# A change to a kernel

A Trainium2 kernel in Tile for eight cores. Each change is traced through the code before it is run; then its result is given, and at the end why.

## The inputs

From the reference program:

~~~python
kernel_name = 'mk_sandwich_d1_jaxref_r8_02f88b'
~~~

The reference program's inputs, by name, type and shape, before any split over the cores:

~~~text
L0_attn_x: bfloat16 [8, 512, 128]
L0_attn_W_in: bfloat16 [128, 128]
L0_attn_W_router: bfloat16 [4, 128]
L0_attn_W_kv: bfloat16 [256, 128]
L0_attn_W_beta: bfloat16 [128, 128]
L0_attn_b_beta: bfloat16 [4, 32]
L0_attn_W_q: bfloat16 [32, 128]
L0_attn_W_out: bfloat16 [128, 32]
L0_ffn_w1_w: bfloat16 [512, 128]
L0_ffn_w1_s: bfloat16 [512]
L0_ffn_w2_w: bfloat16 [512, 128]
L0_ffn_w2_s: bfloat16 [512]
L0_ffn_h1_w: bfloat16 [512, 512]
L0_ffn_h1_s: bfloat16 [512]
L0_ffn_h2_w: bfloat16 [512, 512]
L0_ffn_h2_s: bfloat16 [512]
L0_ffn_w3_w: bfloat16 [128, 512]
L0_ffn_w3_s: bfloat16 [128]
~~~

## The kernel

This version passes the check below. Parts that the changes do not touch are left out, as marked.

~~~python
# ... lines 1 to 3 stand in the diff
from contextlib import ExitStack
from itertools import chain
dt = mybir.dt
A = mybir.AluOpType
F = mybir.ActivationFunctionType
AX = mybir.AxisListType.X
T = 512
NB = 4
NS = 32
WS = [88, 104, 104, 112, 104]
WO = [0, 88, 192, 296, 408]
NW = len(WS)
WM = max(WS)
G = 4
PC = 24
HD = 12
f32, f16, bf16 = dt.float32, dt.float16, dt.bfloat16
def input_shard_spec():
    return {"L0_attn_x": (("core_a", "core_b", "hbm"), None, None)}
def kernel(tc, ins, outs):
    nc = tc.nc
    x_in = ins["L0_attn_x"]
    g = lambda k: ins[k][:]
    V, S, PE, GP, SP = nc.vector, nc.scalar, nc.tensor, nc.gpsimd, nc.sync
    with ExitStack() as es:
        cst = es.enter_context(tc.sbuf_pool(name="cst", bufs=1))
        big = es.enter_context(tc.sbuf_pool(name="big", bufs=1))
# ... lines 31 to 35 left out
        def bank(dtype=f32, name="bank"):
            return mps.tile([128, 2048 // (4 if dtype == f32 else 2)], dtype, name=name, bufs=3 if name == "bank" else 2)
        def pbank(dtype=f32):
            return bank(dtype, "pbank")
# ... lines 40 to 44 left out
        SP.dma_start(out=xs[:, 0], in_=xsrc[:, 0])
# ... lines 46 to 53 left out
        SP.dma_start(out=miscf[:, 0:128], in_=miscd[:, 0:128])
        GP.dma_start(out=miscf[:, 128:387], in_=miscd[:, 128:387])
        ident = miscf[:, 0:128]
        iotap = miscf[:, 370:371]
        trimask = miscf[:, 371:387]
        m16 = cst.tile([128, 370], f16, name="m16")
        ident16 = m16[:, 0:128]
        tri16 = m16[:, 128:248]
        iota0 = m16[:, 248:370]
        identb = cst.tile([128, 128], bf16, name="identb")
        Mt = [big.tile([128, WM // 2, 2, 128], f16, name=f"M{h}") for h in range(2)]
        hist = big.tile([128, 128, NS], f16, name="hist")
        histT = big.tile([128, 128, NS], f16, name="histT")
        Slast = big.tile([128, NS], f16, name="Slast")
        xres = big.tile([WM, NW, 128], bf16, name="xres")
        woT = big.tile([128, 128], f32, name="woT")
        w1s = big.tile([128, 1, 512], bf16, name="w1s")
        w2s = big.tile([128, 1, 512], bf16, name="w2s")
        h1s = big.tile([128, 4, 512], bf16, name="h1s")
        h2s = big.tile([128, 4, 512], bf16, name="h2s")
        w3s = big.tile([128, 4, 128], bf16, name="w3s")
        s3b = big.tile([128, 128], bf16, name="s3b")
        wkvT = big.tile([128, NB, 64], bf16, name="wkvT")
        wbT = big.tile([128, 128], bf16, name="wbT")
        bb = big.tile([128, 128], bf16, name="bb")
        qtok = big.tile([WM, NW, NS], f32, name="qtok")
        smh = big.tile([WM, NW, NB], f32, name="smh")
        act = big.tile([WM, NW, NB], f16, name="act")
        uw16 = big.tile([WM, NW, NB], f16, name="uw16")
        xtok = big.tile([WM, NW, 128], f16, name="xtok")
        mine = big.tile([WM, NW, 128], bf16, name="mine")
        halfm = big.tile([128, 4], f32, name="halfm")
# ... lines 86 to 97 stand in the diff
        sv = {}
        def rsqrt(pool, var, P, n, nm, eps=1e-5):
            v = pool.tile([128, n], f32, name=nm + "v")
            r = pool.tile([128, n], f32, name=nm + "r")
            V.tensor_scalar(v[0:P], var, eps, None, op0=A.add)
            sv["pow"] = GP.tensor_tensor(r[0:P], v[0:P], neghalf[0:P, 0:n], op=A.pow)
            return r
        wk = es.enter_context(tc.sbuf_pool(name="wk", bufs=2))
        wk1 = es.enter_context(tc.sbuf_pool(name="wk1", bufs=1))
        rot = {
            nm: [wk1.tile([128, NS], f16, name=f"{nm}{k}") for k in range(4)] for nm in ("U", "dZ", "th", "ct")
        }
        pst = es.enter_context(tc.sbuf_pool(name="pst", bufs=1))
        es2 = es.enter_context(ExitStack())
        stp = es2.enter_context(tc.sbuf_pool(name="stp", bufs=2))
        pes = es.enter_context(ExitStack())
        pro = pes.enter_context(tc.sbuf_pool(name="pro", bufs=1))
        wnat = pro.tile([128, 5, 128], bf16, name="wnat")
        SP.dma_start(out=wnat[:, 0], in_=g("L0_attn_W_in")[:, :])
        SP.dma_start(out=wnat[0:32, 4], in_=g("L0_attn_W_q")[:, :])
        SP.dma_start(out=wnat[32:36, 4], in_=g("L0_attn_W_router")[:, :])
        SP.dma_start(out=xs[:, 1:4], in_=xsrc[:, 1:4])
        SP.dma_start(out=wnat[:, 1:3], in_=g("L0_attn_W_kv").rearrange("(a p) d -> p a d", p=128))
        SP.dma_start(out=wnat[:, 3], in_=g("L0_attn_W_beta")[:, :])
        SP.dma_start(out=bb[:], in_=g("L0_attn_b_beta").rearrange("n i -> (n i)").partition_broadcast(128))
        wout = pro.tile([128, 32], bf16, name="wout")
        SP.dma_start(out=wout[:], in_=g("L0_attn_W_out")[:, :])
        st = pro.tile([128, 4, 6], f32, name="st")
        mv = pro.tile([128, 4, 2], f32, name="mv")
        xh = pro.tile([128, 4, 128], f32, name="xh")
        xhT = pro.tile([128, 512], f32, name="xhT")
        th0 = xh[:].rearrange("p c d -> p (c d)")
        xp = pro.tile([128, 560], f32, name="xp")
        winT = pro.tile([128, 128], f32, name="winT")
        wrq = pro.tile([128, 36], f32, name="wrq")
        lg = pro.tile([WM, NW, 4], f32, name="lg")
        mx = pro.tile([WM, NW], f32, name="mx")
        sm = pro.tile([WM, NW, 4], f32, name="sm")
        sms = pro.tile([WM, NW], f32, name="sms")
        cmp = pro.tile([WM, NW, 4, 4], f32, name="cmp")
        eq = pro.tile([WM, NW, 4, 4], f32, name="eq")
        rk = pro.tile([WM, NW, 4], f32, name="rk")
        uw = pro.tile([WM, NW, 4], f32, name="uw")
        def moments(c0, c1):
            for c in range(c0, c1):
                V.bn_stats(st[:, c], xs[:, c])
# ... lines 144 to 152 stand in the diff
            r = slice(c0 * 128, c1 * 128)
            pxt = bank()
            for c in range(c0, c1):
                PE.transpose(pxt[:, c * 128 : (c + 1) * 128], xh[:, c], ident)
            yield
            S.copy(xhT[:, r], pxt[:, r])
            yield
            pxp = bank()
            for c in range(c0, c1):
                rc = slice(c * 128, c * 128 + 128)
                PE.matmul(pxp[:, rc], winT[:], xhT[:, rc], start=True, stop=True)
                yield
            S.activation(th0[:, r], pxp[:, r], F.Tanh, scale=0.5)
            yield
            V.scalar_tensor_tensor(xp[:, r], th0[:, r], 1.0, pxp[:, r], op0=A.add, op1=A.mult)
            yield
        def route(w0, w1):
            n_ = w1 - w0
            ws = slice(w0, w1)
            plq = bank()
            for w in range(w0, w1):
                PE.matmul(
                    plq[0:WM, w * 36 : w * 36 + 36], xp[:, WO[w] : WO[w] + WM], wrq[:], start=True, stop=True
                )
            yield
# ... lines 178 to 206 stand in the diff
            PE.transpose(pxk[0:WM, 0:128], xp[:, WO[w] : WO[w] + WM], ident)
            S.copy(xtok[:, w], pxk[0:WM, 0:128])
        win = {}
        def prep(w):
            W = WS[w]
            WG = W + 1
            d = {}
            win[w] = d
            pcb = pbank()
            pc = pcb[:, 480:484]
            PE.matmul(pc[0:W], tri16[0:W, 0:W], act[0:W, w], start=True, stop=True)
            for n in range(4):
                PE.matmul(
                    pcb[:, n * W : (n + 1) * W],
                    act[0:W, w, n : n + 1].to_broadcast([W, 128]),
                    tri16[0:W, 0:W],
                    start=True,
                    stop=True,
                )
            yield
            posA = wk.tile([WM, 4], f32, name="posA")
            V.tensor_tensor(posA[0:W], pc[0:W], act[0:W, w], op=A.mult)
            pcv = pcb[:, 0 : 4 * W].rearrange("p (n t) -> p n t", n=4)
            cm = wk.tile([1, 1], f32, name="cm")
            ci = wk.tile([1, 1], dt.int32, name="ci")
            V.tensor_reduce(cm[:], pcv[0:1, :, W - 1], axis=AX, op=A.max)
            Gm = wk1.tile([WM, 4, WM + 2], f16, name="Gm")
# ... lines 234 to 236 left out
            pos = wk.tile([128, 4 * WM], f16, name="pos", bufs=1)
# ... lines 238 to 243 left out
            px = pbank()
            for n in range(4):
                PE.matmul(px[:, n * W : n * W + W], xtok[0:W, w], Gm[0:W, n, 1:WG], start=True, stop=True)
            pw = px[:, 480:488].rearrange("p (z n) -> p z n", z=2)
# ... lines 248 to 257 left out
            xc = wk1.tile([128, 4 * WM], f16, name="xc")
            S.copy(xc[:, 0 : 2 * W], px[:, 0 : 2 * W])
            oh = wk.tile([128, 4, WM], f16, name="oh", bufs=3)
# ... lines 261 to 263 left out
            wc = wk.tile([WM, 2, 4], f32, name="wc")
# ... lines 265 to 267 left out
            pk = pbank()
# ... lines 269 to 278 left out
            wb = wk1.tile([WM, 2, 4, 32], f32, name="wb")
# ... lines 280 to 284 left out
            kv = pk[0:W, 0:256].rearrange("p (n k j) -> p n k j", n=4, k=2)
            ksq = wk1.tile([WM, 4, 32], f32, name="ksq")
            S.activation(ksq[0:W], kv[:, :, 0], F.Square)
            yield
            ss = wk.tile([WM, 4], f32, name="ss")
            V.tensor_reduce(ss[0:W], ksq[0:W], axis=AX, op=A.add)
            nrm = wk.tile([WM, 4], f32, name="nrm")
            GP.tensor_tensor(nrm[0:W], ss[0:W], halfm[0:W], op=A.pow)
            yield
            zb = wk1.tile([WM, 128], f32, name="zb")
            V.tensor_tensor(zb[0:W], pk[0:W, 256:384], bb[0:W], op=A.add)
            yield
            tA = wk1.tile([WM, 4, 2, 32], f16, name="tA")
            tB = wk1.tile([WM, 4, 2, 32], f16, name="tB")
            S.activation(zb[0:W], zb[0:W], F.Tanh, scale=0.5)
            yield
            z4 = zb[0:W].rearrange("p (n i) -> p n i", n=4)
            V.tensor_scalar(zb[0:W], zb[0:W], 0.5, 0.5, op0=A.mult, op1=A.add)
            S.mul(tB[0:W, :, 0], kv[:, :, 1], -1.0)
            yield
            V.tensor_tensor(tA[0:W, :, 0], z4, wb[0:W, 1], op=A.mult)
            yield
            V.tensor_tensor(tA[0:W, :, 1], z4, tA[0:W, :, 0], op=A.subtract)
            SP.dma_start(
                out=scrA[w][:].rearrange("n p q i -> p n (q i)"), in_=tA[0:W].rearrange("p n q i -> p n (q i)")
            )
            yield
            V.tensor_scalar(nrm[0:W], nrm[0:W], 1e-6, None, op0=A.add)
            yield
# ... lines 314 to 325 stand in the diff
            PE.transpose(ptk[:, 0:W], kn[0:W].rearrange("p n i -> p (n i)"), ident16[0:W, 0:W])
            ptw = pbank()
            PE.transpose(ptw[:, 0:W], wb[0:W, 0].rearrange("p n i -> p (n i)"), ident[0:W, 0:W])
            yield
            kncol = wk.tile([128, WM], f16, name="kncol")
            wkcol = wk.tile([128, WM], f16, name="wkcol")
            okcol = wk.tile([128, WM], f16, name="okcol")
            wcol = wk.tile([128, WM], f32, name="wcol")
            omw = wk.tile([128, WM], f32, name="omw")
            S.mul(kncol[:, 0:W], ptk[:, 0:W], -1.0)
            S.copy(wcol[:, 0:W], ptw[:, 0:W])
            yield
            V.memset(wkcol[:, 0:1], 0.0)
            V.tensor_tensor(wkcol[:, 1:W], kncol[:, 1:W], wcol[:, 0 : W - 1], op=A.mult)
            GP.tensor_tensor(okcol[:, 0:W], kncol[:, 0:W], wkcol[:, 0:W], op=A.subtract)
            GP.tensor_scalar(omw[:, 0:W], wcol[:, 0:W], -1.0, 1.0, op0=A.mult, op1=A.add)
            d.update(kncol=kncol, wkcol=wkcol, okcol=okcol, wcol=wcol, omw=omw)
            d["bcb"] = wk.tile([128, WM, 2, NS], f16, name="bcb")
            d["KV"] = wk.tile([128, WM, NS], f16, name="KV")
            d["mc"] = {}
            d["ready"] = True
            yield
            for n in range(4):
                V.tensor_scalar(oh[:, n, 0:W], pos[:, n * W : n * W + W], iotap, None, op0=A.is_equal)
                yield
        def fetchb(w, a, b):
            SP.dma_start(
                out=win[w]["bcb"][:, a:b].rearrange("p t q i -> p (t q i)"),
                in_=scrA[w][:, a:b].rearrange("n t q i -> n (t q i)").unsqueeze(1).to_broadcast([4, 32, (b - a) * 64]),
            )
        def fetch(w, a, b):
            d = win[w]
            H = WS[w] // 2
# ... lines 359 to 365 stand in the diff
        def build(w, a, b):
            d = win[w]
            L = b - a
            H = WS[w] // 2
            half = int(a >= H)
            stg = d["stg", half][:, a - half * H : b - half * H]
            mc = stp.tile([128, PC, 2, NS], f16, name="mc")
            d["mc"][a] = mc
            h = (L + 1) // 2
            for lo, hi in ((0, h), (h, L)):
                cb = lambda c: c[:, a + lo : a + hi].unsqueeze(2).to_broadcast([128, hi - lo, NS])
                GP.tensor_tensor(d["KV"][:, a + lo : a + hi], stg[:, lo:hi, 0], cb(d["kncol"]), op=A.mult)
                yield
                GP.tensor_tensor(mc[:, lo:hi, 1], stg[:, lo:hi, 1], cb(d["wkcol"]), op=A.mult)
# ... lines 380 to 403 stand in the diff
        def spread(w, a, b):
            H = WS[w] // 2
            h = 0 if a < H else 1
            mc = win[w]["mc"][a]
            for n in range(4):
                sl = slice(32 * n, 32 * n + 32)
                SP.dma_start(out=Mt[h][sl, a - h * H : b - h * H, :, sl], in_=mc[sl, 0 : b - a])
        def pieces(w, half):
            W = WS[w]
            lo, hi = (0, W // 2) if half == 0 else (W // 2, W)
            return [(a, min(a + PC, hi)) for a in range(lo, hi, PC)]
        def step(w, s, last):
            d = win[w]
            W = WS[w]
            H = W // 2
            M = Mt[0][:, s] if s < H else Mt[1][:, s - H]
            bcb = d["bcb"]
# ... lines 421 to 438 stand in the diff
            if s < W - 1:
                V.tensor_tensor(ct, th, bcb[:, s + 1, 0], op=A.mult)
            if s == 0:
                S.copy(hist[:, 0], prev)
            dst = hist[:, s + 1]
            V.scalar_tensor_tensor(dst, th, d["wcol"][:, s : s + 1], U, op0=A.mult, op1=A.add)
            if last:
                V.scalar_tensor_tensor(Slast[:], th, d["wcol"][:, s : s + 1], U, op0=A.mult, op1=A.add)
            sv.update(S2=prev, S1=dst, th=th, dZ=dZ, ct=ct)
        def busy(n, pd):
            for _ in range(n):
                PE.matmul(pd, ident16, ident16.unsqueeze(1).to_broadcast([128, 4, 128]), start=True, stop=True)
        def hbank():
            return hps.tile([128, 4, NB, NS], f32, name="ph", bufs=2)[:].rearrange("p j n i -> p (j n i)")
        def flush(w, a, b):
            SP.dma_start(out=hd[w % 2][a:b].rearrange("q p i -> p q i"), in_=hist[:, a:b])
        def stats(src, P):
            st_ = wk.tile([128, 6], f32, name="lnst")
            mv_ = wk.tile([128, 2], f32, name="lnmv")
            V.bn_stats(st_[0:P], src)
# ... lines 459 to 461 left out
            return mv_[0:P, 0:1], rsqrt(wk, mv_[0:P, 1:2], P, 1, "ln")[0:P]
# ... lines 463 to 476 left out
        def readout(w, sq):
            W = WS[w]
            oh = win[w]["oh"]
# ... lines 480 to 528 left out
        def readout_last(w, sq):
            W = WS[w]
            oh = win[w]["oh"]
            prod = prods(WM)
            hi = histT[:].rearrange("p x i -> p (x i)").rearrange("p (i x) -> p i x", i=NS)
            for a in range(4):
                pt = pbank(f16) if a % 2 else hbank().bitcast(f16)
# ... lines 536 to 551 left out
            for q in range(8):
                ph = phs[q]
                pr = prod[q // 4][0:W, q % 4 * 4 : q % 4 * 4 + 4]
# ... lines 555 to 654 left out
        def post(w):
# ... lines 656 to 691 left out
            pf = bank()
            for kk in range(4):
                PE.matmul(
                    pf[0:W, 0:128], ha[:, kk * W : (kk + 1) * W], w3s[:, kk], start=(kk == 0), stop=(kk == 3)
                )
            yield
            yield from layernorm_add(pf[0:W, 0:128], mine[0:W, w], W, x1[0:W])
        def ffn_weights():
            for nm, t_ in (("w1", w1s), ("w2", w2s), ("h1", h1s), ("h2", h2s), ("w3", w3s)):
                SP.dma_start_transpose(out=t_[:], in_=g(f"L0_ffn_{nm}_w")[:, :])
        def scales_load():
            sc = prods(128)[0].rearrange("p a b c -> p (a b c)").bitcast(bf16).rearrange("p (k o) -> p k o", k=4)
            for k, nm in enumerate(("w1", "w2", "h1", "h2")):
                SP.dma_start(out=sc[:, k], in_=g(f"L0_ffn_{nm}_s").partition_broadcast(128))
            SP.dma_start(out=s3b[:], in_=g("L0_ffn_w3_s").partition_broadcast(128))
            return sc
        def ffn_scales_gp():
            GP.tensor_scalar(sc[:, 1], sc[:, 1], 0.5, None, op0=A.mult)
            yield
            for k, t_ in enumerate((w1s, w2s)):
                for hf in range(2):
                    r = slice(hf * 256, hf * 256 + 256)
                    GP.tensor_tensor(t_[:, 0, r], t_[:, 0, r], sc[:, k, r], op=A.mult)
                    yield
# ... lines 716 to 741 stand in the diff
            if w + 1 < NW:
                W1 = WS[w + 1]
                fetch(w + 1, 0, W1 // 2)
                fetchb(w + 1, 0, W1)
# ... lines 746 to 751 stand in the diff
                GP.memset(Mt[h][:, a : min(a + 12, WM // 2)].rearrange("p a b c -> p (a b c)").bitcast(f32), 0.0)
# ... lines 753 to 766 stand in the diff
        V.tensor_copy(m16[:], miscf[:, 0:370])
        V.tensor_scalar(wrq[:], pwq[:, 0:36], 0.5, None, op0=A.mult)
        go(pj0, 3)
# ... lines 770 to 851 stand in the diff
                if s == H - 6:
                    cnt = nc.values_load(win[w]["ci"][0:1, 0:1], min_val=0, max_val=W)
            if w + 1 < NW:
                flush(w, H - H % 8, H + 1)
                hload(w, 0, H + 1)
                for p in pieces(w + 1, 0):
                    spread(w + 1, *p)
            with ExitStack() as nest:
                for s0 in range(H, W, G):
                    nest.enter_context(tc.If(cnt > s0))
                    for s in range(s0, s0 + G):
                        step(w, s, s == s0 + G - 1)
            sv.update(S1=Slast[:], S2=None)
            if w + 1 < NW:
# ... lines 866 to 871 stand in the diff
            (recv,) = cc.sems
            cc.remote_dma_broadcast_einops(
                every[:].rearrange("p r w d -> p r (w d)"),
                mine[:, w0:w1].rearrange("p w d -> p (w d)"),
                remote_sem=recv,
                repeat="R p f -> S p R f",
            )
            cc.wait_inc(recv, 16, acquire=[every[:]])
        def store(every, w0, w1):
            for w in range(w0, w1):
                SP.dma_start(
                    out=outs[0][:, WO[w] : WO[w] + WS[w]].rearrange("b p d -> p b d"),
                    in_=every[0 : WS[w], :, w - w0],
                )
        L = NW - 1
        every0 = evp.tile([WM, 8, L, 128], bf16, name="every0")
        every1 = evp.tile([WM, 8, 1, 128], bf16, name="every1")
        groups = [list(range(8))]
        tail = post(L)
        next(tail)
        with tc.collective(replica_groups=groups, shared_outs=[every0[:]], sems=1) as cc:
            for k, _ in enumerate(chain(*posts)):
                if k < 10 or k % 2:
                    next(tail, None)
# ... lines 896 to 904 left out
~~~

## The check

Each version is built for the chip and then run in the instruction-level simulator with its race detector on. The run must end, and the outputs must be finite and agree with the reference within bounds. A version can fail by a data race, a semaphore race, a deadlock, NaN or inf, wrong values, a read of memory that it has not written, or a refusal by the build. The simulator fills memory that was never written with NaN and refuses most reads of bytes that still belong to an earlier tile. Tile gives a tile its slot at its first write; tiles of one tag take their slots in the order in which the code first writes them, while other ready work may be reordered; a deadlock over slots is found when the kernel is built.

## Change 1, to the kernel above

~~~diff
--- before.py
+++ after.py
@@ -1,3 +1,4 @@
+import math
 import numpy as np
 import concourse.bass as bass
 from concourse import mybir
@@ -86,12 +87,16 @@
         neghalf = big.tile([128, 4], f32, name="neghalf")
         V.memset(halfm[:], 0.5)
         V.memset(neghalf[:], -0.5)
-        V.memset(hist[:].rearrange("p s i -> p (s i)").bitcast(f32), 0.0)
+        ebase = big.tile([128, 4], f32, name="ebase")
+        V.memset(ebase[:], math.e)
+        histf = hist[:].rearrange("p s i -> p (s i)").bitcast(f32)
+        V.memset(histf[:, 0:1536], 0.0)
         V.memset(Slast[:], 0.0)
         warm = big.tile([128, 1], f32, name="warm")
         warm2 = big.tile([128, 1], f32, name="warm2")
-        S.activation(warm2[:], halfm[:, 0:1], F.Tanh)
+        S.activation(warm2[:], halfm[:, 0:1], F.Gelu)
         GP.tensor_tensor(warm[:], halfm[:, 0:1], halfm[:, 0:1], op=A.pow)
+        GP.memset(histf[:, 1536:2048], 0.0)
         scrA = [dram.tile([NB, W, 2, NS], f16, name=f"scrA{w}") for w, W in enumerate(WS)]
         scrB = [dram.tile([NB, W, 2, NS], f16, name=f"scrB{w}") for w, W in enumerate(WS)]
         hd = [dram.tile([128, 128, NS], f16, name=f"hd{k}") for k in range(2)]
@@ -144,9 +149,9 @@
             for c in range(c0, c1):
                 V.bn_aggr(mv[:, c], st[:, c])
             return rsqrt(pro, mv[:, c0:c1, 1], 128, c1 - c0, f"rx{c0}")
-        def normalize(c0, c1, rstd):
+        def normalize(E, c0, c1, rstd):
             for c in range(c0, c1):
-                V.tensor_scalar(
+                E.tensor_scalar(
                     xh[:, c], xs[:, c], mv[:, c, 0:1], rstd[:, c - c0 : c - c0 + 1], op0=A.subtract, op1=A.mult
                 )
         def project(c0, c1):
@@ -178,29 +183,46 @@
             lq = plq[0:WM, w0 * 36 : w1 * 36].rearrange("p (w c) -> p w c", c=36)
             V.tensor_copy(lg[:, ws], lq[:, :, 32:36])
             S.copy(qtok[:, ws], lq[:, :, 0:32])
+            yield
             B4 = [WM, n_, 4]
             V.tensor_reduce(mx[:, ws], lg[:, ws], axis=AX, op=A.max)
+            yield
             V.tensor_tensor(sm[:, ws], lg[:, ws], mx[:, ws].unsqueeze(2).to_broadcast(B4), op=A.subtract)
-            S.activation(sm[:, ws], sm[:, ws], F.Exp)
-            yield
+            yield
+            for w in range(w0, w1):
+                GP.tensor_tensor(sm[:, w], ebase[0:WM], sm[:, w], op=A.pow)
+                yield
             lgm = lg[:, ws].unsqueeze(2).to_broadcast([WM, n_, 4, 4])
             lgn = lg[:, ws].unsqueeze(3).to_broadcast([WM, n_, 4, 4])
+            V.tensor_tensor(eq[:, ws], lgm, lgn, op=A.is_equal)
+            yield
             V.tensor_tensor(cmp[:, ws], lgm, lgn, op=A.is_gt)
-            V.tensor_tensor(eq[:, ws], lgm, lgn, op=A.is_equal)
+            yield
             eqf = eq[:, ws].rearrange("p c n m -> p c (n m)")
             V.tensor_tensor(eqf, eqf, trimask[0:WM].unsqueeze(1).to_broadcast([WM, n_, 16]), op=A.mult)
+            yield
             V.tensor_tensor(cmp[:, ws], cmp[:, ws], eq[:, ws], op=A.add)
+            yield
             V.tensor_reduce(rk[:, ws], cmp[:, ws], axis=AX, op=A.add)
+            yield
+            V.tensor_scalar(act[:, ws], rk[:, ws], 1.5, None, op0=A.is_lt)
+            yield
             V.tensor_reduce(sms[:, ws], sm[:, ws], axis=AX, op=A.add)
-            V.tensor_scalar(act[:, ws], rk[:, ws], 1.5, None, op0=A.is_lt)
+            yield
             V.reciprocal(sms[:, ws], sms[:, ws])
             yield
             V.tensor_tensor(sm[:, ws], sm[:, ws], sms[:, ws].unsqueeze(2).to_broadcast(B4), op=A.mult)
+            yield
             V.tensor_tensor(uw[:, ws], sm[:, ws], act[:, ws], op=A.mult)
+            yield
             V.tensor_reduce(sms[:, ws], uw[:, ws], axis=AX, op=A.add)
+            yield
             V.tensor_scalar(sms[:, ws], sms[:, ws], 1e-8, None, op0=A.add)
+            yield
             V.reciprocal(sms[:, ws], sms[:, ws])
+            yield
             V.tensor_tensor(uw16[:, ws], uw[:, ws], sms[:, ws].unsqueeze(2).to_broadcast(B4), op=A.mult)
+            yield
             V.tensor_scalar(smh[:, ws], sm[:, ws], 0.5, None, op0=A.mult)
         def tokens(w):
             pxk = bank()
@@ -314,12 +336,12 @@
             V.reciprocal(nrm[0:W], nrm[0:W])
             yield
             kn = wk.tile([WM, 4, 32], f16, name="kn")
-            sv["kn"] = V.tensor_tensor(
+            V.tensor_tensor(
                 kn[0:W], kv[:, :, 0], nrm[0:W].unsqueeze(2).to_broadcast([W, 4, 32]), op=A.mult
             )
             yield
-            (V.tensor_copy if w == 0 else S.copy)(tB[0:W, :, 1], kn[0:W])
-            sv["tB"] = SP.dma_start(
+            S.copy(tB[0:W, :, 1], kn[0:W])
+            SP.dma_start(
                 out=scrB[w][:].rearrange("n p q i -> p n (q i)"), in_=tB[0:W].rearrange("p n q i -> p n (q i)")
             )
             ptk = pbank(f16)
@@ -359,7 +381,7 @@
             half = int(a >= H)
             if ("stg", half) not in d:
                 d["stg", half] = stp.tile([128, WM // 2, 2, NS], f16, name="stg")
-            sv["fetch"] = SP.dma_start(
+            SP.dma_start(
                 out=d["stg", half][:, a - half * H : b - half * H].rearrange("p t q i -> p (t q i)"),
                 in_=scrB[w][:, a:b].rearrange("n t q i -> n (t q i)").unsqueeze(1).to_broadcast([4, 32, (b - a) * 64]),
             )
@@ -380,24 +402,18 @@
                 yield from idle(2)
                 GP.tensor_tensor(mc[:, lo:hi, 0], stg[:, lo:hi, 1], cb(d["okcol"]), op=A.mult)
                 yield from idle(2)
-        def build0(a, b):
+        def direct(E, a, b, z):
             d = win[0]
             stg = d["stg", 0]
-            V.tensor_tensor(
-                d["KV"][:, a:b],
-                stg[:, a:b, 0],
-                d["kncol"][:, a:b].unsqueeze(2).to_broadcast([128, b - a, NS]),
-                op=A.mult,
-            )
-            for E, z, c in ((V, 0, "okcol"), (GP, 1, "wkcol")):
-                for n in range(4):
-                    sl = slice(32 * n, 32 * n + 32)
-                    E.tensor_tensor(
-                        Mt[0][sl, a:b, z, sl],
-                        stg[sl, a:b, 1],
-                        d[c][sl, a:b].unsqueeze(2).to_broadcast([32, b - a, NS]),
-                        op=A.mult,
-                    )
+            for n in range(4):
+                sl = slice(32 * n, 32 * n + 32)
+                E.tensor_tensor(
+                    Mt[0][sl, a:b, z, sl],
+                    stg[sl, a:b, 1],
+                    d[("okcol", "wkcol")[z]][sl, a:b].unsqueeze(2).to_broadcast([32, b - a, NS]),
+                    op=A.mult,
+                )
+                yield
         def idle(n):
             for _ in range(n):
                 yield
@@ -421,18 +437,25 @@
             prev = sv["S1"]
             pt = rps[0]
             U, dZ, th, ct = (rot[nm][s % 4][:] for nm in ("U", "dZ", "th", "ct"))
-            PE.matmul(pt, ident16, d["KV"][:, s], start=True, stop=False)
-            if s == 0:
+            first = w == 0 and s == 0
+            if first:
+                PE.matmul(pt, ident16, d["KV"][:, s], start=True, stop=True)
+            else:
+                PE.matmul(pt, ident16, d["KV"][:, s], start=True, stop=False)
+            if first:
+                pass
+            elif s == 0:
                 dZ0 = rot["dZ"][3][:]
                 V.tensor_tensor(dZ0, prev, bcb[:, 0, 1], op=A.mult)
                 PE.matmul(pt, M[:, 0], prev, start=False, stop=False)
                 PE.matmul(pt, ident16, dZ0, start=False, stop=True)
             else:
-                PE.matmul(pt, M[:, 0], sv["S2"], start=False, stop=False)
-                PE.matmul(pt, ident16, sv["dZ"], start=False, stop=False)
+                if w or s > 1:
+                    PE.matmul(pt, M[:, 0], sv["S2"], start=False, stop=False)
+                    PE.matmul(pt, ident16, sv["dZ"], start=False, stop=False)
                 PE.matmul(pt, M[:, 1], sv["th"], start=False, stop=False)
                 PE.matmul(pt, ident16, sv["ct"], start=False, stop=True)
-            if s < W - 1:
+            if s < W - 1 and not first:
                 V.tensor_tensor(dZ, prev, bcb[:, s + 1, 1], op=A.mult)
             S.activation(th, pt, F.Tanh)
             S.activation(U, prev, F.Copy, scale=d["omw"][:, s : s + 1])
@@ -716,26 +739,23 @@
             for q in range(4):
                 GP.tensor_tensor(w3s[:, q], w3s[:, q], s3b[:], op=A.mult)
                 yield
-        def ffn_scales():
-            for k, t_ in ((2, h1s), (3, h2s)):
-                for kk in range(4):
-                    for q in range(4):
-                        r = slice(q * 128, q * 128 + 128)
-                        V.tensor_tensor(t_[:, kk, r], t_[:, kk, r], sc[:, k, r], op=A.mult)
-                        yield
-        ffn_weights()
-        sc = scales_load()
+        def ffn_scales(E, k, t_, n):
+            for kk in range(4):
+                for q in range(0, 512, n):
+                    E.tensor_tensor(t_[:, kk, q : q + n], t_[:, kk, q : q + n], sc[:, k, q : q + n], op=A.mult)
+                    yield
         posts = []
         def run(*gens):
             for g_ in gens:
                 for _ in g_:
                     pass
         def loads(w):
+            while "early" not in sv:
+                yield
             for p in pieces(w, 1):
                 yield from build(w, *p)
                 spread(w, *p)
             if w == 0:
-                posts.append(ffn_scales())
                 yield from ffn_scales_gp()
             while w + 1 < NW and not win.get(w + 1, {}).get("ready"):
                 yield
@@ -746,6 +766,8 @@
                 yield from idle(5)
                 for p in pieces(w + 1, 0):
                     yield from build(w + 1, *p)
+                if w == 0:
+                    yield from ffn_scales(GP, 3, h2s, 256)
                 fetch(w + 1, W1 // 2, W1)
         def zeros(h, n):
             for a in list(range(0, WM // 2, 12))[n]:
@@ -753,14 +775,20 @@
         def go(gen, n):
             for _ in range(n):
                 next(gen, None)
+        def pace(gen, n):
+            while next(gen, posts) is not posts:
+                go(gen, n - 1)
+                yield
+        ffn_weights()
+        sc = scales_load()
         r0 = moments(0, 1)
         V.tensor_copy(identb[:], ident)
-        zeros(0, slice(0, 1))
+        zeros(0, slice(0, 2))
         pwt = bank(bf16)
         PE.transpose(pwt[:, 0:128], wnat[:, 0], identb[:])
         S.copy(winT[:], pwt[:, 0:128])
-        normalize(0, 1, r0)
-        pj0, pj1 = project(0, 1), project(1, 4)
+        normalize(V, 0, 1, r0)
+        pj0, pj1, pj2 = project(0, 1), project(1, 2), project(2, 4)
         go(pj0, 1)
         pwq = pbank(bf16)
         PE.transpose(pwq[:, 0:36], wnat[0:36, 4], identb[0:36, 0:36])
@@ -770,82 +798,250 @@
         r1 = moments(1, 4)
         V.memset(xp[:, 512:560], 0.0)
         run(pj0)
-        normalize(1, 4, r1)
-        ro0, ro1 = route(0, 1), route(1, NW)
+        ro0, ro1, ro2 = route(0, 1), route(1, 2), route(2, NW)
         go(ro0, 1)
         tokens(0)
-        zeros(0, slice(1, 5))
-        go(pj1, 1)
-        go(ro0, 2)
-        go(pj1, 1)
-        p0 = prep(0)
-        go(p0, 1)
-        run(ro0)
-        go(p0, 3)
-        go(pj1, 3)
-        go(p0, 3)
+        go(ro0, 10)
+        zeros(0, slice(2, 4))
+        normalize(V, 1, 3, r1)
+        W = WS[0]
+        H0 = W // 2
+        WG = W + 1
+        d = win[0] = {}
+        pcb = pbank()
+        pc = pcb[:, 480:484]
+        PE.matmul(pc[0:W], tri16[0:W, 0:W], act[0:W, 0], start=True, stop=True)
+        for n in range(4):
+            PE.matmul(
+                pcb[:, n * W : (n + 1) * W],
+                act[0:W, 0, n : n + 1].to_broadcast([W, 128]),
+                tri16[0:W, 0:W],
+                start=True,
+                stop=True,
+            )
         pwu = pbank(bf16)
         for a in range(3):
             PE.transpose(pwu[:, a * 128 : (a + 1) * 128], wnat[:, 1 + a], identb[:])
+        go(pj1, 1)
+        posA = wk.tile([WM, 4], f32, name="posA")
+        V.tensor_tensor(posA[0:W], pc[0:W], act[0:W, 0], op=A.mult)
+        pos = wk.tile([128, 4 * WM], f16, name="pos", bufs=1)
+        S.copy(pos[:, 0 : 4 * W], pcb[:, 0 : 4 * W])
+        go(pj1, 1)
+        Gm = wk1.tile([WM, 4, WM + 2], f16, name="Gm")
+        px = hbank()
+        for n in range(4):
+            V.tensor_scalar(Gm[0:W, n, 0:WG], iota0[0:W, 0:WG], posA[0:W, n : n + 1], None, op0=A.is_equal)
+            PE.matmul(px[:, n * W : n * W + W], xtok[0:W, 0], Gm[0:W, n, 1:WG], start=True, stop=True)
+            go(ro0, 1)
         V.tensor_scalar(wkvT[:].rearrange("p n k -> p (n k)"), pwu[:, 0:256], 0.5, None, op0=A.mult)
+        go(ro0, 1)
         V.tensor_scalar(wbT[:], pwu[:, 256:384], 0.5, None, op0=A.mult)
-        go(p0, 2)
+        go(ro0, 1)
         go(pj1, 1)
-        go(p0, 1)
+        xc = wk1.tile([128, 4 * WM], f16, name="xc")
+        S.copy(xc[:, 0 : 2 * W], px[:, 0 : 2 * W])
+        V.tensor_copy(xc[:, 2 * W : 4 * W], px[:, 2 * W : 4 * W])
+        oh = wk.tile([128, 4, WM], f16, name="oh", bufs=3)
+        cm = wk.tile([1, 1], f32, name="cm")
+        ci = wk.tile([1, 1], dt.int32, name="ci")
+        d.update(oh=oh, ci=ci)
+        run(ro0)
+        V.tensor_reduce(cm[:], pcb[0:1, 0 : 4 * W].rearrange("p (n t) -> p n t", n=4)[:, :, W - 1], axis=AX, op=A.max)
+        normalize(V, 3, 4, r1[:, 2:3])
+        V.tensor_copy(ci[:], cm[:])
+        pk = pbank()
+        for n in range(4):
+            PE.matmul(pk[0:W, n * 64 : n * 64 + 64], xc[:, n * W : n * W + W], wkvT[:, n], start=True, stop=True)
+        for n in range(4):
+            PE.matmul(
+                pk[0:W, 256 + n * 32 : 288 + n * 32],
+                xc[:, n * W : n * W + W],
+                wbT[:, n * 32 : n * 32 + 32],
+                start=True,
+                stop=True,
+            )
+        pw = px[:, 480:488].rearrange("p (z n) -> p z n", z=2)
+        for n in range(4):
+            for z in range(2):
+                PE.matmul(
+                    pw[0:W, z, n : n + 1],
+                    Gm[0:W, n, 1 - z : 1 - z + W],
+                    uw16[0:W, 0, n : n + 1],
+                    start=True,
+                    stop=True,
+                )
+        go(pj1, 1)
+        kv = pk[0:W, 0:256].rearrange("p (n k j) -> p n k j", n=4, k=2)
+        ksq = wk1.tile([WM, 4, 32], f32, name="ksq")
+        S.activation(ksq[0:W], kv[:, :, 0], F.Square)
+        ss = wk.tile([WM, 4], f32, name="ss")
+        V.tensor_reduce(ss[0:W], ksq[0:W], axis=AX, op=A.add)
+        nrm = wk.tile([WM, 4], f32, name="nrm")
+        GP.tensor_tensor(nrm[0:W], ss[0:W], halfm[0:W], op=A.pow)
+        zb = wk1.tile([WM, 128], f32, name="zb")
+        V.tensor_tensor(zb[0:W], pk[0:W, 256:384], bb[0:W], op=A.add)
+        S.activation(zb[0:W], zb[0:W], F.Tanh, scale=0.5)
         run(pj1)
-        go(p0, 2)
-        go(p0, 2)
+        wc = wk.tile([WM, 2, 4], f32, name="wc")
+        V.tensor_copy(wc[0:W], pw[0:W])
         go(ro1, 1)
-        for w in range(1, NW):
-            tokens(w)
-        go(p0, 3)
+        tA = wk1.tile([WM, 4, 2, 32], f16, name="tA")
+        tB = wk1.tile([WM, 4, 2, 32], f16, name="tB")
+        S.mul(tB[0:W, :, 0], kv[:, :, 1], -1.0)
+        wb = wk1.tile([WM, 2, 4, 32], f32, name="wb")
+        V.tensor_copy(
+            wb[0:W].rearrange("p z n i -> p (z n) i"),
+            wc[0:W].rearrange("p z n -> p (z n)").unsqueeze(2).to_broadcast([W, 8, 32]),
+        )
+        z4 = zb[0:W].rearrange("p (n i) -> p n i", n=4)
+        V.tensor_scalar(zb[0:W], zb[0:W], 0.5, 0.5, op0=A.mult, op1=A.add)
+        ptw = pbank()
+        PE.transpose(ptw[:, 0:W], wb[0:W, 0].rearrange("p n i -> p (n i)"), ident[0:W, 0:W])
+        V.tensor_tensor(tA[0:W, :, 0], z4, wb[0:W, 1], op=A.mult)
         go(ro1, 1)
-        S.activation(warm[0:WM], sm[:, NW - 1, 0:1], F.Gelu)
-        go(p0, 4)
-        wo4 = pro.tile([128, 4, 32], bf16, name="wo4")
-        zeros(1, slice(0, 1))
-        go(p0, 2)
-        H0 = WS[0] // 2
-        first = [(0, 8), (8, H0 - PC), (H0 - PC, H0)]
-        fetchb(0, *first[0])
-        fetch(0, *first[0])
-        for p in first[1:]:
-            fetch(0, *p)
-            fetchb(0, *p)
-        fetch(0, H0, WS[0])
-        fetchb(0, H0, WS[0])
-        run(p0)
-        zeros(1, slice(1, 3))
-        run(ro1)
-        V.tensor_copy(wo4[:], wout[:].unsqueeze(1).to_broadcast([128, 4, 32]))
-        pwo = bank(bf16)
-        PE.transpose(pwo[:, 0:128], wo4[:].rearrange("p a b -> p (a b)"), identb[:])
-        V.tensor_copy(woT[:], pwo[:, 0:128])
-        V.memset(mine[:].rearrange("p w d -> p (w d)"), 0.0)
-        build0(0, 3)
-        build0(3, 8)
-        for p in first[1:]:
-            run(build(0, *p))
-            spread(0, *p)
-        zeros(1, slice(3, 5))
-        for w in range(NW):
-            SP.dma_start(out=xres[0 : WS[w], w], in_=x_in[0, WO[w] : WO[w] + WS[w]])
-        pes.close()
+        V.tensor_tensor(tA[0:W, :, 1], z4, tA[0:W, :, 0], op=A.subtract)
+        SP.dma_start(
+            out=scrA[0][:].rearrange("n p q i -> p n (q i)"), in_=tA[0:W].rearrange("p n q i -> p n (q i)")
+        )
+        wcol = wk.tile([128, WM], f32, name="wcol")
+        omw = wk.tile([128, WM], f32, name="omw")
+        S.copy(wcol[:, 0:W], ptw[:, 0:W])
+        V.tensor_scalar(nrm[0:W], nrm[0:W], 1e-6, None, op0=A.add)
+        go(ro1, 1)
+        V.reciprocal(nrm[0:W], nrm[0:W])
+        go(ro1, 1)
+        kn = wk.tile([WM, 4, 32], f16, name="kn")
+        V.tensor_tensor(kn[0:W], kv[:, :, 0], nrm[0:W].unsqueeze(2).to_broadcast([W, 4, 32]), op=A.mult)
+        V.tensor_copy(tB[0:W, :, 1], kn[0:W])
+        SP.dma_start(
+            out=scrB[0][:].rearrange("n p q i -> p n (q i)"), in_=tB[0:W].rearrange("p n q i -> p n (q i)")
+        )
+        GP.tensor_scalar(omw[:, 0:W], wcol[:, 0:W], -1.0, 1.0, op0=A.mult, op1=A.add)
+        go(ro1, 1)
+        kncol = wk.tile([128, WM], f16, name="kncol")
+        wkcol = wk.tile([128, WM], f16, name="wkcol")
+        okcol = wk.tile([128, WM], f16, name="okcol")
+        d.update(kncol=kncol, wkcol=wkcol, okcol=okcol, wcol=wcol, omw=omw, mc={})
+        d["bcb"] = wk.tile([128, WM, 2, NS], f16, name="bcb")
+        d["KV"] = wk.tile([128, WM, NS], f16, name="KV")
+        d["stg", 0] = stp.tile([128, WM // 2, 2, NS], f16, name="stg")
+        NB0, ND = 8, 12
+        stg0 = d["stg", 0]
+        kn32 = wk.tile([128, ND], f32, name="kn32", bufs=1)
+        def rows(dst, src, a, b):
+            for t in range(a, b):
+                for n in range(4):
+                    PE.matmul(
+                        dst[32 * n : 32 * n + 32, t * 64 : t * 64 + 64],
+                        ident16[0:NB0, t : t + 1].to_broadcast([NB0, 32]),
+                        src[0:NB0, n].rearrange("p q i -> p (q i)"),
+                        start=True,
+                        stop=True,
+                    )
+        def evac(dst, src, a, b):
+            S.copy(dst[:, a:b].rearrange("p t q i -> p (t q i)"), src[:, a * 64 : b * 64])
+        pA, pB = bank(), hbank()
+        ptk = pbank(f16)
+        rows(pA, tA, 0, 4)
+        evac(d["bcb"], pA, 0, 4)
+        PE.transpose(ptk[:, 0:W], kn[0:W].rearrange("p n i -> p (n i)"), ident16[0:W, 0:W])
+        rows(pB, tB, 0, 4)
+        S.mul(kncol[:, 0:W], ptk[:, 0:W], -1.0)
+        S.mul(kn32[:], ptk[:, 0:ND], -1.0)
+        pB4 = pB.rearrange("p (t q i) -> p t q i", q=2, i=NS)
+        V.tensor_tensor(
+            d["KV"][:, 0:2],
+            pB4[:, 0:2, 0],
+            kncol[:, 0:2].unsqueeze(2).to_broadcast([128, 2, NS]),
+            op=A.mult,
+        )
+        V.memset(wkcol[:, 0:1], 0.0)
+        V.tensor_tensor(wkcol[:, 1:W], kncol[:, 1:W], wcol[:, 0 : W - 1], op=A.mult)
+        for n in range(4):
+            sl = slice(32 * n, 32 * n + 32)
+            V.tensor_tensor(
+                Mt[0][sl, 1, 1, sl], pB4[sl, 1, 1], d["wkcol"][sl, 1:2].to_broadcast([32, NS]), op=A.mult
+            )
+        evac(stg0, pB, 2, 4)
+        run(direct(GP, 2, 4, 1))
+        V.tensor_tensor(okcol[:, 0:NB0], kncol[:, 0:NB0], wkcol[:, 0:NB0], op=A.subtract)
+        mid = H0 - PC
+        fetchb(0, NB0, mid)
+        fetch(0, NB0, mid)
+        fetch(0, mid, H0)
+        fetchb(0, mid, H0)
+        fetch(0, H0, W)
+        fetchb(0, H0, W)
+        def early():
+            def kvcol(t):
+                S.activation(d["KV"][:, t], stg0[:, t, 0], F.Copy, scale=kn32[:, t : t + 1])
+            zs = chain(*[direct(V, a, a + 2, 0) for a in range(2, ND, 2)])
+            for s in range(ND - 2):
+                if s in (0, 2):
+                    rows(pB, tB, 4 + s, 6 + s)
+                    evac(stg0, pB, 4 + s, 6 + s)
+                    run(direct(GP, 4 + s, 6 + s, 1))
+                elif s in (1, 3):
+                    rows(pA, tA, 3 + s, 5 + s)
+                    evac(d["bcb"], pA, 3 + s, 5 + s)
+                elif s == 4:
+                    GP.tensor_tensor(okcol[:, NB0:W], kncol[:, NB0:W], wkcol[:, NB0:W], op=A.subtract)
+                    run(direct(GP, NB0, ND, 1))
+                    for p in ((ND, mid), (mid, H0)):
+                        run(build(0, *p))
+                        spread(0, *p)
+                    sv["early"] = True
+                    zeros(0, slice(4, 5))
+                    zeros(1, slice(0, 5))
+                    for w in range(NW):
+                        SP.dma_start(out=xres[0 : WS[w], w], in_=x_in[0, WO[w] : WO[w] + WS[w]])
+                kvcol(s + 2)
+                go(zs, 2)
+                if s > 4:
+                    go(ro1, 2)
+                yield
+            run(zs)
+            run(ro1)
+            tokens(1)
+            for n in range(4):
+                V.tensor_scalar(oh[:, n, 0 : WS[0]], pos[:, n * WS[0] : (n + 1) * WS[0]], iotap, None, op0=A.is_equal)
+                if n % 2:
+                    yield
+            yield from prep(1)
+        def rest():
+            yield from pj2
+            for w in range(2, NW):
+                tokens(w)
+                yield
+            yield from pace(ro2, 2)
+            wo4 = pro.tile([128, 4, 32], bf16, name="wo4")
+            V.tensor_copy(wo4[:], wout[:].unsqueeze(1).to_broadcast([128, 4, 32]))
+            yield
+            pwo = bank(bf16)
+            PE.transpose(pwo[:, 0:128], wo4[:].rearrange("p a b -> p (a b)"), identb[:])
+            V.tensor_copy(woT[:], pwo[:, 0:128])
+            yield
+            GP.memset(mine[:].rearrange("p w d -> p (w d)"), 0.0)
+        posts += [rest(), ffn_scales(V, 2, h1s, 128)]
         sv.update(S1=Slast[:])
         for w in range(NW):
             W = WS[w]
             H = W // 2
             ld = loads(w)
-            pr = prep(w + 1) if w + 1 < NW else iter(())
+            pr = early() if w == 0 else prep(w + 1) if w + 1 < NW else iter(())
             for s in range(H):
                 if s == H - 1:
                     run(pr, ld)
+                    if w == 0:
+                        run(*posts)
+                        posts.clear()
                 step(w, s, s == H - 1)
                 if s % 8 == 7 and w + 1 < NW:
                     flush(w, s - 7, s + 1)
                 next(ld, None)
                 slots = 2 - int(next(pr, 0) is None)
-                ready = posts if s >= HD else posts[:-1]
+                ready = posts if s >= HD else () if w == 0 else posts[:-1]
                 for g_ in list(ready[:slots]):
                     if next(g_, posts) is posts:
                         posts.remove(g_)
@@ -866,6 +1062,7 @@
                 flush(w, H + 1, W + 1)
                 hload(w, H + 1, W + 1)
                 posts.append(post(w))
+        pes.close()
         es2.close()
         evp = es.enter_context(tc.sbuf_pool(name="evp", bufs=1))
         def send(cc, every, w0, w1):
~~~

### Trace

1. The diff, in order.
 - Import: `math`.
 - Setup: `ebase` [128,4] is new. The `hist` zeroing is split between V and GP. The `warm2` function becomes Gelu.
 - `normalize`: takes an engine.
 - `route`: more yields, and Exp becomes a GP pow on `sm[:, w]`.
 - `prep`: drops the `sv["kn"]` and `sv["tB"]` names and copies `kn` on S. `fetch` drops `sv["fetch"]`.
 - `build0` becomes `direct`, writing `Mt[0]` one quadrant at a time.
 - `step`: window 0 omits terms at s = 0 and s = 1.
 - `ffn_scales`: split over V and GP. `loads` waits for `early`.
 - Prologue: window 0 is written inline. Slots 0..7 come from PE broadcasts into `pA` (tag bank) and `pB` (tag ph). `early` and `rest` are generators.
 - Window 0: new `posts` handling. `pes.close()` moves after the loop.

2. `hist` holds 128*32 f16 = 2048 f32 words. V zeroes 0:1536 and GP zeroes 1536:2048, so all of it is covered. `warm2` is not read by any printed line.

3. Is the pow legal and finite? `ebase[0:WM]` is [112,4], equal to `sm[:, w]`, both in SBUF. The exponent is logit minus maximum, at most 0, so the result lies in [0,1] with one entry equal to 1. The later sum is at least 1 and the reciprocal is finite.

4. Does `act` exist before the cumulative matmul? `go(ro0, 1)` issues the `plq` matmul. The next ten resumptions are: lg copy, max, subtract, pow (one window), eq, gt, trimask, add, rank, act. The tenth writes `act[:, 0:1]`. Four more run in the Gm loop and two after it, and `run(ro0)` writes `uw16` and `smh` before the `pw` matmuls. This closes exactly on the count.

5. Projection columns. `pj0` gives xp 0:128, enough for window 0 (0:112). `pj1` gives 128:256, and window 1 reads 88:200 after `run(pj1)`. `pj2` gives 256:512, and `rest` drains it before `tokens(2)`, which reads 192:304. Window 4 reads 408:520, whose tail is covered by the memset of 512:560. `normalize(V, 1, 3, r1)` precedes `pj1`. `normalize(V, 3, 4, r1[:, 2:3])` indexes 0:1 of column 2, which belongs to chunk 3. `th0` aliases `xh`, but `pj1` overwrites only chunk 1, while `pj2` still needs chunks 2 and 3.

6. Can PSUM slots form a cycle?
 - pbank has two: pwq, pcb, pwu, pk, ptw, ptk. The last read of `pcb` (`cm`) precedes the first write of `pk`. The last read of `pwu` (`wbT`) precedes `ptw`. The last read of `pk` (`kn`) precedes `ptk`.
 - ph has two: `px`, then `pB`.
 - bank has three: pj1's two, then ro1's plq (read at its second resumption), then `pA`. The last use of `pA` is at early s = 3, and the next `bank()` is in `tokens(1)` after s = 9. `rest` starts only at s >= 12.
 No tile needs a later tile's slot before its own last read.

7. Are the `rows` operands legal? For t and n, lhsT is `ident16[0:8, t]` broadcast to [8,32], rhs is [8,64] f16, and the output is partitions 32n..32n+31, columns 64t..64t+63. K = 8 and M = 32, and the Trainium skill's TensorE page allows output starts 0/32/64/96. All rows start at partition 0, so one row tile is used and no cross-row-tile bank clash arises. t = 7 ends at column 512, exactly one bank. Each product is a complete single matmul, so a later `start=True` clearing bits does no harm. The value is row t of the source on quadrant n, the same layout as the `scrA` broadcast.

8. Does each step find KV? KV[0:2] comes from `pB4`. Loop trip s calls `step(0, s)` and then early trip s, which runs `kvcol(s + 2)`. Step 2 uses trip 0's write, and step 11 uses trip 9's. stg0 rows 2:4 are evacuated up front, 4:6 at trip 0, 6:8 at trip 2, and 8:20 by `fetch(0, NB0, mid)` with mid = 44-24 = 20. Rows 12:20 and 20:44 of KV come from `build` at trip 4. kn32 has 12 columns, and t reaches 11. Rows 0 and 1 of stg0 stay unwritten; `direct` starts at 2 and `build` at 12, so none reads them.

9. Does each step find M? z = 1: row 1 is written inline, 2:4 before the loop, 4:6 at trip 0, 6:8 at trip 2, 8:12 at trip 4. z = 0: `zs` has four yields per pair of rows and two are taken per trip, so rows 2:4 finish at trip 1, before step 2; rows 4:6 at trip 3, before step 4; rows 10:12 at trip 9, before step 10. okcol 0:8 exists up front, and 8:W is formed at trip 4, before rows 8:10 are needed at trip 6.

10. Do unzeroed parts of M get read? Blocks are 0,12,24,36,48. `slice(0, 2)` and `slice(2, 4)` zero rows 0:48, and window 0 uses 0:44. Rows 48:56 and all of `Mt[1]` are zeroed at trip 4. `ld` is resumed before `pr`, so `loads(0)` first sees "early" at trip 5 and its spreads follow the zeros.

11. bcb timing: step s reads row s+1. Rows 0:4 are up front, so steps 0..2 close. Step 3 reads row 4, evacuated at trip 1; step 5 reads row 6, evacuated at trip 3; step 7 reads row 8, fetched. The fetches 8:20, 20:44 and 44:88 complete it.

12. Are the omitted terms zero? S1 = Slast = 0 at s = 0, so M[:,0]*S and dZ0 vanish. At s = 1, S2 is that same zero tile, and the dZ of step 0 would be 0. Step 1 still adds `M[:, 1]` on th and ct. Its group opens with `start=True` and closes with ct. At s = 0 dZ is unwritten, and its reader is guarded by `if w or s > 1`. Step 2 uses S2 = hist[1] and the dZ of step 1. The arithmetic is unchanged.

13. Does moving work to `rest` starve a reader? `early` finishes ro1 and `tokens(1)` before `prep(1)`. `pos` (bufs=1) is read into `oh` before `prep(1)` rewrites it. By s = 43, where `run(pr, ld)` and `run(*posts)` finish what is left, win[1] is ready, so the waiting loop in `loads` ends, and ro2, tokens 2..4, woT and mine are complete before window 1. At s < 12, `ready` is `()` for w == 0, and slicing it is harmless. h1s (k = 2) and h2s (k = 3) are both scaled by then, and sc has no reader in the scaling code after that point.

14. stp slots: the third stg (window 1 half 0) follows all reads of stg0. Each mc is spread before the next but one. wk1 tiles tA and tB are last read at trip 3 and before `prep(1)`.

15. Quadrants and engines: `direct` has both SBUF inputs on the same `sl`, so the Vector hang condition is absent. GP reads only SBUF. `early` reads kernel-scope W while w is 0, so W = 88.

16. Space: `pro`, about 10 KiB, now lives through the loop. The pools of the printed loop were opened before it, and evp opens after both closes. The full total cannot be formed, because `prods` and `post` tiles are left out. The visible tiles sum far enough below 208 KiB (roughly 185) to make overflow unlikely. Readers of the dropped `sv` names would sit in left-out lines; none is printed.

17. Weighing: no fault was found. The riskiest new access is step 2 reading M row 2, closed by `go(zs, 2)` at trips 0 and 1. What remains is the unseen space total. The forecast is a pass.

Verdict before the run: it passes the check (chance of passing: 83 in 100).

### Result

The version passed the check.

## Why change 1 passed

A near version deadlocked:

~~~text
concourse.bass_interp.DeadlockException: Deadlock detected!
Tile pos_723 (needed by I-724, InstTensorCopy from kernel.py::260) is waiting for a slot of tag 'pos' (without tag= or offset=, a tile's tag is its name) of pool 'wk' (bufs=1); all of that tag's slots are held by pos_316.
If the tiles on a line above must be live at the same time, raise bufs= for their tag or give some of them another tag.
Core 0, ins I-733, InstActivation from kernel.py::461 deadlocked waiting for instruction I-724, InstTensorCopy from kernel.py::260 to start in instruction I-733
[cut]
~~~

From that version to this one (the hunks that bear on the fault; 13 others are left out):

~~~diff
--- before.py
+++ after.py
@@ -962,32 +974,46 @@
         fetch(0, H0, W)
         fetchb(0, H0, W)
-        run(direct(GP, NB0, ND, 1))
-        for p in ((ND, mid), (mid, H0)):
-            run(build(0, *p))
-            spread(0, *p)
-        zeros(0, slice(3, 5))
-        zeros(1, slice(0, 5))
-        ffn_weights()
-        sc = scales_load()
-        for w in range(NW):
-            SP.dma_start(out=xres[0 : WS[w], w], in_=x_in[0, WO[w] : WO[w] + WS[w]])
         def early():
-            parts = [direct(V, a, a + 2, 0) for a in range(2, ND, 2)]
-            for _ in pace(chain(*parts), 3):
-                next(ro1, None)
-                yield
+            def kvcol(t):
+                S.activation(d["KV"][:, t], stg0[:, t, 0], F.Copy, scale=kn32[:, t : t + 1])
+            zs = chain(*[direct(V, a, a + 2, 0) for a in range(2, ND, 2)])
+            for s in range(ND - 2):
+                if s in (0, 2):
+                    rows(pB, tB, 4 + s, 6 + s)
+                    evac(stg0, pB, 4 + s, 6 + s)
+                    run(direct(GP, 4 + s, 6 + s, 1))
+                elif s in (1, 3):
+                    rows(pA, tA, 3 + s, 5 + s)
+                    evac(d["bcb"], pA, 3 + s, 5 + s)
+                elif s == 4:
+                    GP.tensor_tensor(okcol[:, NB0:W], kncol[:, NB0:W], wkcol[:, NB0:W], op=A.subtract)
+                    run(direct(GP, NB0, ND, 1))
+                    for p in ((ND, mid), (mid, H0)):
+                        run(build(0, *p))
+                        spread(0, *p)
+                    sv["early"] = True
+                    zeros(0, slice(4, 5))
+                    zeros(1, slice(0, 5))
+                    for w in range(NW):
+                        SP.dma_start(out=xres[0 : WS[w], w], in_=x_in[0, WO[w] : WO[w] + WS[w]])
+                kvcol(s + 2)
+                go(zs, 2)
+                if s > 4:
+                    go(ro1, 2)
+                yield
+            run(zs)
             run(ro1)
             tokens(1)
-            yield
+            for n in range(4):
+                V.tensor_scalar(oh[:, n, 0 : WS[0]], pos[:, n * WS[0] : (n + 1) * WS[0]], iotap, None, op0=A.is_equal)
+                if n % 2:
+                    yield
             yield from prep(1)
         def rest():
-            for n in range(4):
-                V.tensor_scalar(oh[:, n, 0:W], pos[:, n * W : n * W + W], iotap, None, op0=A.is_equal)
-                yield
             yield from pj2
             for w in range(2, NW):
                 tokens(w)
                 yield
-            yield from ro2
+            yield from pace(ro2, 2)
             wo4 = pro.tile([128, 4, 32], bf16, name="wo4")
             V.tensor_copy(wo4[:], wout[:].unsqueeze(1).to_broadcast([128, 4, 32]))
@@ -1014,5 +1042,5 @@
                 next(ld, None)
                 slots = 2 - int(next(pr, 0) is None)
-                ready = posts if s >= HD else posts[:-1]
+                ready = posts if s >= HD else () if w == 0 else posts[:-1]
                 for g_ in list(ready[:slots]):
                     if next(g_, posts) is posts:
~~~

The easiest break was over `pos`, a tag of pool `wk` with `bufs=1`. Window 0's tile is written inline and read four times into `oh`. `prep(1)` then writes the next `pos`, which needs that single slot. In this version `early()` issues the four `V.tensor_scalar(oh[:, n, 0 : WS[0]], pos[...]...)` reads before `yield from prep(1)`, so the old tile's readers come first.

The near version had those reads at the head of `rest()`. Its `posts` list is not printed; if `rest()` was its only member, `ready = posts if s >= HD else posts[:-1]` first ran it at s = 12. There `early()` yielded from `pace(chain(*parts), 3)`, once more after `tokens(1)`, and then entered `prep(1)`. The near version's `direct` and `ND` are not printed; with those of this version the chain has 20 yields, three per trip, which makes seven trips and puts the entry at s = 8. On that count the old one's four reads fall at s = 12 to 15, and the message shows that the new `pos` was first written in the code before they were complete.

The message names the same tag: `pos_723`, needed by I-724, waits while `pos_316` holds all slots. Which engine runs I-724 is not printed. The message has a later InstActivation waiting for I-724 to start, which would fit a copy in the Scalar queue, ahead of the step work that Vector must finish before its reads of the old tile. The rule used here, that Tile gives a tile its slot at its first write, comes from the check's description; that the old tile still held the single slot comes from the message.

On a chip. No chip run of this version is shown, and a pass in the simulator leaves that open.

The trace in hindsight. The forecast was right. Step 13 decided it: "`pos` (bufs=1) is read into `oh` before `prep(1)` rewrites it". Step 14 is false in "Each mc is spread before the next but one": window 1 has H = 52, so `pieces(1, 0)` gives 0:24, 24:48 and 48:52, and all three are built before the first `spread(w + 1, *p)`, with two slots. No cycle follows, likely because the spreads need nothing queued behind the third build on GP. Step 16 rests on left-out tiles and an unshown "roughly 185". Step 17 named M row 2 as riskiest, while the near version broke on `pos`. The pass settles the space doubt and the slot doubts in the build.

To carry over. When readers of a `bufs=1` tile move into generators that are advanced in turns, count the trips and check that every read of the old tile is issued before the generator that first writes the next tile of that tag.
